# A change to a kernel

A Trainium2 kernel in Tile. Each change is traced through the code before it is run; then its result is given, and at the end why.

## The inputs

From the reference program:

~~~python
kernel_name = 'mk_seq_postln_d1_jaxref_r2_72dee5'
_drawn_inputs = setup_inputs
def setup_inputs(seed: int=0):
    np.random.seed(seed)
    _w = jnp.asarray
    def _L0_attn_setup():
        import jax, jax.numpy as jnp
        import numpy as np
        D_MODEL = 512
        NUM_HEADS = 16
        B, S = (1, 2048)
        key = jax.random.key(seed)
        kx, kq, kk, kv, ko = jax.random.split(key, 5)
        std = (1.0 / D_MODEL) ** 0.5
        def trunc(k):
            return std * jax.random.truncated_normal(k, -3.0, 3.0, (D_MODEL, D_MODEL), dtype=jnp.float32)
        return {'x': jax.random.normal(kx, (B, S, D_MODEL), dtype=jnp.float32), 'W_Q': trunc(kq), 'W_K': trunc(kk), 'W_V': trunc(kv), 'W_O': trunc(ko)}
    _L0_attn_in = _L0_attn_setup()
    def _L0_ffn_setup():
        import jax, jax.numpy as jnp
        import numpy as np
        B, S, D, E = (2, 1024, 512, 8)
        key = jax.random.key(seed)
        ks = jax.random.split(key, 5)
        x = jax.random.normal(ks[0], (B, S, D), dtype=jnp.float32)
        router_w = jax.random.normal(ks[1], (E, D), dtype=jnp.float32) * 0.02
        router_b = jnp.zeros((E,), dtype=jnp.float32)
        expert_w = jax.random.normal(ks[2], (E, D, D), dtype=jnp.float32) * 0.02
        expert_b = jnp.zeros((E, D), dtype=jnp.float32)
        return {'x': x, 'router_w': router_w, 'router_b': router_b, 'expert_w': expert_w, 'expert_b': expert_b}
    _L0_ffn_in = _L0_ffn_setup()
    _d = {'L0_attn_x': _L0_attn_in['x'], 'L0_attn_W_Q': _L0_attn_in['W_Q'], 'L0_attn_W_K': _L0_attn_in['W_K'], 'L0_attn_W_V': _L0_attn_in['W_V'], 'L0_attn_W_O': _L0_attn_in['W_O'], 'L0_ffn_router_w': _L0_ffn_in['router_w'], 'L0_ffn_router_b': _L0_ffn_in['router_b'], 'L0_ffn_expert_w': _L0_ffn_in['expert_w'], 'L0_ffn_expert_b': _L0_ffn_in['expert_b']}
    _x0 = _d['L0_attn_x']
    _d['L0_attn_x'] = jax.random.normal(jax.random.fold_in(jax.random.key(seed), 1), (8, 1024, 512), dtype=_x0.dtype)
    del _x0
    return _d
def setup_inputs(seed=0):
    import zlib
    import numpy as np
    out = dict(_drawn_inputs(seed))
    spreads = {'L0_ffn_router_b': (0.0, 0.1), 'L0_ffn_expert_b': (0.0, 0.347)}
    factors = {}
    for name, (base, spread) in spreads.items():
        noise = np.random.default_rng([zlib.crc32(name.encode()), seed]).standard_normal(out[name].shape)
        drawn = base * np.exp(spread * noise) if base else spread * noise
        out[name] = jnp.asarray(drawn.astype(out[name].dtype))
    for name, factor in factors.items():
        out[name] = (out[name] * factor).astype(out[name].dtype)
    return out
~~~

## The kernel

This version passes the check below.

~~~python
import math
from contextlib import ExitStack
import concourse.bass as bass
import concourse.tile as tile
from concourse import mybir
from concourse._compat import with_exitstack
from concourse.masks import make_identity
F32 = mybir.dt.float32
BF16 = mybir.dt.bfloat16
I32 = mybir.dt.int32
AF = mybir.ActivationFunctionType
ALU = mybir.AluOpType
AX = mybir.AxisListType
PSUM = bass.MemoryType.PSUM
DRAM = bass.MemoryType.DRAM
P = 128
HD = 32
NSEG = 2
EPS = 1e-5
MASKED = -1e30
ROW = 128
@with_exitstack
def attn_moe_kernel(ctx: ExitStack, tc: tile.TileContext, x, xT, wqT, wkT, wvT, woT, rwT, rb, ewT, eb, out):
    nc = tc.nc
    B, S, D = x.shape
    E = rwT.shape[1]
    NH = D // HD
    NK = D // P
    HG = P // HD
    NQT = S // P
    TT = B * NQT
    TSEG = TT // NSEG
    SEG = TSEG * P
    BSEG = B // NSEG
    NTILE = (SEG + E * (P - 1)) // P
    NTOK = B * S
    scale = 1.0 / math.sqrt(HD)
    const = ctx.enter_context(tc.tile_pool(name="const", bufs=1))
    dram = ctx.enter_context(tc.tile_pool(name="dram", bufs=1, space=DRAM))
    ps_s = ctx.enter_context(tc.tile_pool(name="ps_s", bufs=3, space=PSUM))
    ps_1 = ctx.enter_context(tc.tile_pool(name="ps_1", bufs=1, space=PSUM))
    ps_v = ctx.enter_context(tc.tile_pool(name="ps_v", bufs=1, space=PSUM))
    def bank(name):
        return ps_1.tile([P, 512], F32, tag="bank", name=name)
    ident = const.tile([P, P], F32, name="ident")
    make_identity(nc, ident)
    ident_b = const.tile([P, P], BF16, name="ident_b")
    make_identity(nc, ident_b)
    before = const.tile([P, P], F32, name="before")
    nc.gpsimd.memset(before, 1.0)
    nc.gpsimd.affine_select(
        out=before, in_=before, compare_op=ALU.is_gt, fill=0.0, base=0,
        pattern=[[1, P]], channel_multiplier=-1,
    )
    ones = const.tile([P, P], F32, name="ones")
    nc.gpsimd.memset(ones, 1.0)
    eps = const.tile([P, 1], F32, name="eps")
    nc.gpsimd.memset(eps, EPS)
    rev_i = const.tile([P, E], I32, name="rev_i")
    nc.gpsimd.iota(rev_i, pattern=[[-1, E]], base=E, channel_multiplier=0)
    rev = const.tile([P, E], F32, name="rev")
    nc.vector.tensor_copy(rev, rev_i)
    first_i = const.tile([P, NTILE], I32, name="first_i")
    nc.gpsimd.iota(first_i, pattern=[[P, NTILE]], base=0, channel_multiplier=0)
    first = const.tile([P, NTILE], F32, name="first")
    nc.vector.tensor_copy(first, first_i)
    tok_i = const.tile([P, TT], I32, name="tok_i")
    nc.gpsimd.iota(tok_i, pattern=[[P, TT]], base=0, channel_multiplier=1)
    tok = const.tile([P, TT], F32, name="tok")
    nc.vector.tensor_copy(tok, tok_i)
    empty_i = const.tile([P, NTILE], I32, name="empty_i")
    nc.gpsimd.iota(empty_i, pattern=[[1, NTILE]], base=NTOK, channel_multiplier=NTILE)
    empty = const.tile([P, NTILE, 2], F32, name="empty")
    nc.gpsimd.memset(empty, 0.0)
    nc.vector.tensor_copy(empty[:, :, 0], empty_i)
    rw_sb = const.tile([P, NK, E], F32, name="rw_sb")
    nc.scalar.dma_start(out=rw_sb, in_=rwT.rearrange("(k p) e -> p k e", p=P))
    rb_sb = const.tile([P, E], F32, name="rb_sb")
    nc.scalar.dma_start(out=rb_sb, in_=rb.to_broadcast([P, E]))
    logits = const.tile([P, TT, E], F32, name="logits")
    big = const.tile([P, E, NK, D], F32, name="big")
    x1_seg = [dram.tile([SEG, D], F32, name=f"x1_{s}", tag=f"x1_{s}") for s in range(NSEG)]
    slots = [dram.tile([NTILE * P, ROW], F32, name=f"slots_{s}", tag=f"slots_{s}") for s in range(NSEG)]
    records = [t.rearrange("(j p) c -> p j c", p=P)[:, :, 0:2] for t in slots]
    for s in range(NSEG):
        nc.scalar.dma_start(out=records[s], in_=empty)
    route_p = ctx.enter_context(tc.tile_pool(name="route", bufs=1))
    rec = [None] * NSEG
    gat = [None] * NSEG
    sca = [None] * NSEG
    exp_of = [None] * NSEG
    def tile3(name, shape, dt=F32):
        return route_p.tile(shape, dt, tag=name, name=name)
    def route(s):
        v = {}
        sh, sht = [P, TSEG, E], [P, NTILE, E]
        lg = logits[:, s * TSEG : (s + 1) * TSEG, :]
        def weights():
            v["top"] = top = tile3("r_top", [P, TSEG])
            nc.vector.tensor_reduce(top, lg, AX.X, ALU.max)
            v["pr"] = pr = tile3("r_pr", sh)
            nc.vector.tensor_tensor(pr, lg, top.unsqueeze(2).to_broadcast(sh), ALU.subtract)
            nc.scalar.activation(pr, pr, AF.Exp)
        def records_of_tokens():
            top, pr = v["top"], v["pr"]
            den = tile3("r_den", [P, TSEG])
            nc.vector.tensor_reduce(den, pr, AX.X, ALU.add)
            nc.vector.reciprocal(den, den)
            nc.vector.tensor_tensor(pr, pr, den.unsqueeze(2).to_broadcast(sh), ALU.mult)
            v["token"] = token = tile3(f"r_token{s}", [P, 2 * TSEG + ROW - 2])
            nc.vector.memset(token[:, 2 * TSEG :], 0.0)
            token2 = token[:, : 2 * TSEG].rearrange("p (t c) -> p t c", c=2)
            nc.vector.tensor_copy(token2[:, :, 0], tok[:, s * TSEG : (s + 1) * TSEG])
            nc.vector.tensor_reduce(top, pr, AX.X, ALU.max)
            nc.vector.tensor_copy(token2[:, :, 1], top)
        def one_hot():
            top, pr = v["top"], v["pr"]
            oh = tile3("r_oh", sh)
            nc.vector.tensor_tensor(oh, pr, top.unsqueeze(2).to_broadcast(sh), ALU.is_equal)
            nc.vector.tensor_tensor(oh, oh, rev.unsqueeze(1).to_broadcast(sh), ALU.mult)
            nc.vector.tensor_reduce(top, oh, AX.X, ALU.max)
            v["hot"] = hot = tile3("r_hot", sh)
            nc.vector.tensor_tensor(
                hot, rev.unsqueeze(1).to_broadcast(sh), top.unsqueeze(2).to_broadcast(sh), ALU.is_equal
            )
        def ranks():
            n = TSEG * E
            hot2 = v["hot"].rearrange("p t e -> p (t e)")
            ps = bank(f"rank_ps_{s}")
            nc.tensor.matmul(ps[:, :n], lhsT=before, rhs=hot2, start=True, stop=True)
            nc.tensor.matmul(ps[:, n : 2 * n], lhsT=ones, rhs=hot2, start=True, stop=True)
            both = tile3("r_both", [P, 2, TSEG, E])
            nc.vector.tensor_copy(both.rearrange("p a t e -> p (a t e)"), ps[:, : 2 * n])
            v["rank"], v["each"] = both[:, 0], both[:, 1]
        def running_sums():
            run = [tile3("r_run0", sh), tile3("r_run1", sh)]
            src, step, i = v["each"], 1, 0
            while step < TSEG:
                dst = run[i % 2]
                nc.vector.tensor_copy(dst[:, :step, :], src[:, :step, :])
                nc.vector.tensor_tensor(
                    dst[:, step:, :], src[:, step:, :], src[:, : TSEG - step, :], ALU.add
                )
                src, step, i = dst, step * 2, i + 1
            v["src"] = src
        def ends():
            cnt_i = tile3("r_cnt_i", [P, E], I32)
            nc.vector.tensor_scalar_add(cnt_i, v["src"][:, TSEG - 1, :], float(P - 1))
            nc.vector.tensor_scalar(
                cnt_i, cnt_i, 7, 7, ALU.logical_shift_right, ALU.logical_shift_left
            )
            cnt = tile3("r_cnt", [P, E])
            nc.vector.tensor_copy(cnt, cnt_i)
            v["end"] = end = tile3("r_end", [P, E])
            nc.vector.tensor_copy(end, cnt)
            for e in range(1, E):
                nc.vector.tensor_tensor(end[:, e : e + 1], end[:, e : e + 1], end[:, e - 1 : e], ALU.add)
            v["base"] = base = tile3("r_base", [P, E])
            nc.vector.tensor_tensor(base, end, cnt, ALU.subtract)
        def slot_of_each():
            pos = tile3("r_pos3", sh)
            nc.vector.tensor_tensor(pos, v["src"], v["each"], ALU.subtract)
            nc.vector.tensor_tensor(pos, pos, v["rank"], ALU.add)
            nc.vector.tensor_tensor(pos, pos, v["base"].unsqueeze(1).to_broadcast(sh), ALU.add)
            nc.vector.tensor_tensor(pos, pos, v["hot"], ALU.mult)
            slot = tile3("r_slot", [P, TSEG])
            nc.vector.tensor_reduce(slot, pos, AX.X, ALU.add)
            v["slot_i"] = slot_i = tile3(f"r_slot_i{s}", [P, TSEG], I32)
            nc.vector.tensor_copy(slot_i, slot)
        def scatter(t0):
            for t in range(t0, t0 + 2):
                nc.gpsimd.indirect_dma_start(
                    out=slots[s][:, :],
                    out_offset=bass.IndirectOffsetOnAxis(ap=v["slot_i"][:, t : t + 1], axis=0),
                    in_=v["token"][:, 2 * t : 2 * t + ROW],
                    in_offset=None,
                    bounds_check=P * NTILE - 1,
                    oob_is_err=True,
                )
        def experts_of_tiles():
            past = tile3("r_past", sht)
            nc.vector.tensor_tensor(
                past, first.unsqueeze(2).to_broadcast(sht), v["end"].unsqueeze(1).to_broadcast(sht), ALU.is_ge
            )
            ex = tile3("r_ex", [P, NTILE])
            nc.vector.tensor_reduce(ex, past, AX.X, ALU.add)
            exp_of[s] = tile3(f"r_ex_i{s}", [P, NTILE], I32)
            nc.vector.tensor_scalar_min(exp_of[s], ex, float(E - 1))
        def fetch_records():
            rec[s] = tile3(f"r_rec{s}", [P, NTILE, 2])
            nc.sync.dma_start(out=rec[s], in_=records[s])
        def rows():
            sca[s] = tile3(f"r_sca{s}", [P, NTILE], I32)
            nc.vector.tensor_copy(sca[s], rec[s][:, :, 0])
            gat[s] = tile3(f"r_gat{s}", [P, NTILE], I32)
            nc.vector.tensor_scalar(
                gat[s], rec[s][:, :, 0], -float(s * SEG), float(SEG - 1), ALU.add, ALU.min
            )
        def wait():
            pass
        return (
            [weights, wait, records_of_tokens, one_hot, ranks, running_sums, ends, slot_of_each]
            + [lambda t0=t0: scatter(t0) for t0 in range(0, TSEG, 2)]
            + [experts_of_tiles, wait, wait, wait, fetch_records, wait, wait, wait, rows]
        )
    AHEAD = 4
    class experts:
        def __init__(self, st):
            pool = lambda name, bufs: st.enter_context(tc.tile_pool(name=name, bufs=bufs))
            self.gp, self.fp, bp = pool("gather", AHEAD + 3), pool("ffn", 3), pool("bias", 1)
            eb_sb = bp.tile([E, D], F32, name="eb_sb")
            nc.sync.dma_start(out=eb_sb, in_=eb.rearrange("a (e o) -> (a e) o", e=E))
            eb_parts = bp.tile([E, 3, D], BF16, name="eb_parts")
            self.bias = bp.tile([3, E, D], BF16, name="bias")
            self.ones = bp.tile([3, P], BF16, name="bias_ones")
            nc.vector.memset(self.ones, 1.0)
            for i in range(3):
                nc.vector.tensor_copy(eb_parts[:, i], eb_sb)
                if i < 2:
                    nc.vector.tensor_tensor(eb_sb, eb_sb, eb_parts[:, i], ALU.subtract)
                nc.sync.dma_start(out=self.bias[i : i + 1], in_=eb_parts[:, i])
            self.got, self.turned, self.y, self.normed = {}, {}, {}, {}
        def step(self, todo, i):
            if i == 0:
                for a in range(AHEAD):
                    self.fetch(*todo[a])
                self.turn(*todo[0])
            if i + AHEAD < len(todo):
                self.fetch(*todo[i + AHEAD])
            if i + 1 < len(todo):
                self.turn(*todo[i + 1])
            if i < len(todo):
                self.times(*todo[i])
            if i:
                self.store(*todo[i - 1])
            if i < len(todo):
                self.norm(*todo[i])
        def fetch(self, s, j):
            g = self.gp.tile([P, D], F32, tag="g", name=f"g_{s}_{j}")
            nc.gpsimd.indirect_dma_start(
                out=g,
                out_offset=None,
                in_=x1_seg[s][:, :],
                in_offset=bass.IndirectOffsetOnAxis(ap=gat[s][:, j : j + 1], axis=0),
                bounds_check=SEG - 1,
                oob_is_err=True,
            )
            e = nc.values_load(
                exp_of[s][0:1, j : j + 1],
                engines=[mybir.EngineType.PE],
                min_val=0,
                max_val=E - 1,
                skip_runtime_bounds_check_because="a count of at most E, cut to E - 1",
            )
            self.got[s, j] = g, e
        def turn(self, s, j):
            g, _ = self.got[s, j]
            t_ps = bank(f"gT_ps_{s}_{j}")
            for k in range(NK):
                nc.tensor.transpose(t_ps[:, k * P : (k + 1) * P], g[:, k * P : (k + 1) * P], ident)
            gT = self.fp.tile([P, NK, P], F32, tag="gT", name=f"gT_{s}_{j}")
            nc.scalar.copy(gT.rearrange("p k t -> p (k t)"), t_ps)
            self.turned[s, j] = gT
        def times(self, s, j):
            _, e = self.got[s, j]
            gT = self.turned.pop((s, j))
            self.y[s, j] = y_ps = ps_s.tile([P, 2, 512], F32, tag="s", name=f"y_{s}_{j}")[:, 0]
            nc.tensor.matmul(
                y_ps, lhsT=self.ones, rhs=self.bias[:, bass.ds(e, 1), :].rearrange("p a o -> p (a o)"),
                start=True, stop=False,
            )
            for k in range(NK):
                nc.tensor.matmul(
                    y_ps, lhsT=gT[:, k, :],
                    rhs=big[:, bass.ds(e, 1), k, :].rearrange("p a o -> p (a o)"),
                    start=False, stop=(k == NK - 1),
                )
        def norm(self, s, j):
            (g, _), y_ps = self.got.pop((s, j)), self.y.pop((s, j))
            h = self.fp.tile([P, D], F32, tag="y", name=f"yh_{s}_{j}")
            nc.vector.scalar_tensor_tensor(h, y_ps, rec[s][:, j, 1:2], g, ALU.mult, ALU.add)
            stats = self.fp.tile([P, 6], F32, tag="stats", name=f"ystats_{s}_{j}")
            nc.vector.bn_stats(stats, h)
            mv = self.fp.tile([P, 2], F32, tag="mv", name=f"ymv_{s}_{j}")
            nc.vector.bn_aggr(mv, stats)
            rstd = self.fp.tile([P, 1], F32, tag="rstd", name=f"yrstd_{s}_{j}")
            nc.scalar.activation(rstd, mv[:, 1:2], AF.Sqrt, bias=eps)
            self.normed[s, j] = h, mv, rstd
        def store(self, s, j):
            h, mv, rstd = self.normed.pop((s, j))
            nc.vector.reciprocal(rstd, rstd)
            nc.vector.tensor_scalar(h, h, mv[:, 0:1], rstd, ALU.subtract, ALU.mult)
            nc.gpsimd.indirect_dma_start(
                out=out,
                out_offset=bass.IndirectOffsetOnAxis(ap=sca[s][:, j : j + 1], axis=0),
                in_=h,
                in_offset=None,
                bounds_check=NTOK - 1,
                oob_is_err=False,
            )
    def attention():
        with ExitStack() as st:
            pool = lambda name, bufs: st.enter_context(tc.tile_pool(name=name, bufs=bufs))
            wp, hp, cp, work, small = pool("w", 1), pool("h", 5), pool("ctx", 6), pool("work", 1), pool("small", 4)
            NRAW = 7
            st2 = ExitStack()
            pool2 = lambda name, bufs: st2.enter_context(tc.tile_pool(name=name, bufs=bufs))
            vp, prob, raw = pool2("v", 1), pool2("prob", 4), pool2("raw", NRAW)
            NG = NH // HG
            NC = S // 512
            NP = B * NG
            HALF = NQT // 2
            w_sb = {name: big[:, i] for i, name in enumerate(("wq", "wk", "wv"))}
            w_sb["wo"] = wp.tile([P, NK, D], F32, name="wo")
            ewT_todo = list(range(E))
            def load_expert(i):
                ewT_todo.remove(i)
                nc.sync.dma_start(out=big[:, i], in_=ewT[i].rearrange("(k p) o -> p k o", p=P))
            ones_b = const.tile([P, P], BF16, name="ones_b")
            nc.gpsimd.memset(ones_b, 1.0)
            wide_mask = const.tile([P, 640], BF16, name="wide_mask")
            nc.gpsimd.memset(wide_mask, 0.0)
            nc.gpsimd.affine_select(
                out=wide_mask[:, 512:], in_=wide_mask[:, 512:], compare_op=ALU.is_ge, fill=-MASKED,
                base=0, pattern=[[-1, P]], channel_multiplier=1,
            )
            parts = const.tile([P, NQT, HG, HD], BF16, name="parts")
            nc.gpsimd.memset(parts, 0.0)
            rwx = const.tile([P, NK, HD], F32, name="rwx")
            nc.gpsimd.memset(rwx, 0.0)
            rwc = const.tile([P, NK, HD], F32, name="rwc")
            nc.gpsimd.memset(rwc, 0.0)
            power = const.tile([P, HALF], F32, name="power")
            nc.gpsimd.memset(power, -0.5)
            fold = const.tile([P, E], F32, name="fold")
            nc.vector.tensor_tensor(fold, ident[:, 0:E], ident[:, HD : HD + E], ALU.add)
            for k in range(2, NK):
                nc.vector.tensor_tensor(fold, fold, ident[:, k * HD : k * HD + E], ALU.add)
            xT_sb, Q, K, V, H, MV, ctxT, mT = {}, {}, {}, {}, {}, {}, {}, {}
            def load_w(name, w, k0=0, k1=NK):
                nc.sync.dma_start(
                    out=w_sb[name][:, k0:k1], in_=w.rearrange("(k p) o -> p k o", p=P)[:, k0:k1]
                )
            def load_x(b, c, k0=0, k1=NK):
                xT_sb[b, c] = big[:, 3 + c]
                nc.sync.dma_start(
                    out=xT_sb[b, c][:, k0:k1],
                    in_=xT[b].rearrange("(k p) s -> p k s", p=P)[:, k0:k1, c * 512 : c * 512 + 512],
                )
            def halves(name, mm, after, get=bank):
                cell = {}
                def first():
                    cell["ps"] = get(name)
                    for k in range(NK // 2):
                        mm(cell["ps"], k)
                def second():
                    for k in range(NK // 2, NK):
                        mm(cell["ps"], k)
                    after(cell["ps"])
                return first, second
            def project_qk(n, c, name, get=bank):
                b, g = divmod(n, NG)
                dst = Q if name == "wq" else K
                if c == 0:
                    at = 2 * (name == "wk")
                    dst[n] = big[:, 5 + n % 3, at : at + 2, :].rearrange("p k t -> p (k t)")
                cols = slice(c * 512, c * 512 + 512)
                def mm(ps, k):
                    nc.tensor.matmul(
                        ps, lhsT=w_sb[name][:, k, g * P : (g + 1) * P], rhs=xT_sb[b, c][:, k, :],
                        start=(k == 0), stop=(k == NK - 1),
                    )
                def after(ps):
                    if name == "wq":
                        nc.vector.tensor_scalar_mul(dst[n][:, cols], ps, -scale)
                    else:
                        nc.vector.tensor_copy(dst[n][:, cols], ps)
                return halves(f"ps_{name}_{n}_{c}", mm, after, get)
            v_free = list(range(NQT + HALF))
            v_slot = {}
            def project_v(b, i):
                c, o = divmod(i * P, 512)
                def after(ps):
                    v_slot[b, i] = v_free.pop(0)
                    V[b, i] = vp.tile([P, D], F32, tag=f"V{v_slot[b, i]}", name=f"V_{b}_{i}")
                    nc.vector.tensor_copy(V[b, i], ps)
                return halves(
                    f"psv_{b}_{i}",
                    lambda ps, k: nc.tensor.matmul(
                        ps, lhsT=xT_sb[b, c][:, k, o : o + P], rhs=w_sb["wv"][:, k, :],
                        start=(k == 0), stop=(k == NK - 1),
                    ),
                    after,
                )
            def part(qt, c0, c1, at=0, to=0):
                return qt, c0, c1, at, to + c0
            m_units = [[part(2, 0, 384), part(0, 0, 128, 384, 384)], [part(4, 0, 512)]]
            m_units += [[part(4, 512, 640), part(1, 0, 256, 128, 640)]]
            m_units += [[part(5, 0, 384)], [part(5, 384, 768)], [part(6, 0, 448)], [part(6, 448, 896)]]
            m_units += [[part(3, 0, 512)], [part(7, 0, 512)], [part(7, 512, 1024)]]
            assert S == 1024 and sum(c1 - c0 for us in m_units for _, c0, c1, _, _ in us) == P * 36
            NU = len(m_units)
            low, lowA, sums, raws = {}, {}, {}, {}
            rows_todo, rows_at, logged, split = [], {}, {}, {}
            def maxima(n, u):
                if u == 0:
                    low[n] = small.tile([P, NQT, HG], F32, tag="low", name=f"low_{n}")
                    lowA[n] = small.tile([P, NQT, HG], F32, tag="lowA", name=f"lowA_{n}")
                    sums[n] = small.tile([P, NQT, HG], F32, tag="sums", name=f"sums_{n}")
                tiles = [ps_s.tile([P, 2, 512], F32, tag="s", name=f"m_{n}_{u}_{pr}") for pr in range(2)]
                for qt, c0, c1, at, _ in m_units[u]:
                    for h in range(HG):
                        r = slice(h * HD, h * HD + HD)
                        nc.tensor.matmul(
                            tiles[h // 2][:, h % 2, at : at + c1 - c0], lhsT=Q[n][r, qt * P : (qt + 1) * P],
                            rhs=K[n][r, c0:c1], start=True, stop=True,
                        )
                for h in range(HG):
                    if m_units[u][0][1] == 0:
                        raws[n, h] = raw.tile([P, S], F32, tag="raw", name=f"raw_{n}_{u}_{h}")
                    for qt, c0, c1, at, to in m_units[u]:
                        w, last = c1 - c0, c1 == (qt + 1) * P
                        least = low[n] if last else lowA[n]
                        nc.vector.tensor_tensor_reduce(
                            out=raws[n, h][:, to : to + w], in0=tiles[h // 2][:, h % 2, at : at + w],
                            in1=wide_mask[:, 640 - w :] if last else wide_mask[:, :w],
                            scale=1.0, scalar=lowA[n][:, qt, h : h + 1] if c0 else -MASKED,
                            op0=ALU.add, op1=ALU.min, accum_out=least[:, qt, h : h + 1],
                        )
                        if last:
                            rows_todo.append((n, qt, h, raws[n, h], to - c0))
            credit = [0.0]
            def exp_sums(t):
                room = NRAW - (HG if m_units[(t + 1) % NU][0][1] == 0 else 0)
                credit[0] = min(credit[0], 0) + P * 36 * HG / NU
                while rows_todo:
                    held = len({id(r[3]) for r in rows_todo})
                    if credit[0] <= 0 and held <= room:
                        break
                    n, qt, h, a, to = rows_todo.pop(0)
                    w = (qt + 1) * P
                    credit[0] -= w
                    nc.scalar.activation(
                        a[:, to : to + w], a[:, to : to + w], AF.Exp, scale=-1.0, bias=low[n][:, qt, h : h + 1],
                        accum_out=sums[n][:, qt, h : h + 1],
                    )
                    if (qt, h) == (NQT - 1, HG - 1):
                        nc.scalar.activation(sums[n], sums[n], AF.Ln)
                        logged[n] = t
            def split_maxima(n):
                t = sums[n]
                nc.vector.tensor_tensor(t, t, low[n], ALU.subtract)
                nc.vector.tensor_copy(parts[:, :, :, 0], t)
                for i in range(1, 3):
                    nc.vector.tensor_tensor(t, t, parts[:, :, :, i - 1], ALU.subtract)
                    nc.vector.tensor_copy(parts[:, :, :, i], t)
            def turn_maxima(n):
                assert split[n]
                t_ps = ps_1.tile([P, S], BF16, tag="bank", name=f"mT_ps_{n}")
                for qt in range(NQT):
                    nc.tensor.transpose(
                        t_ps[:, qt * P : (qt + 1) * P], parts[:, qt].rearrange("p h d -> p (h d)"), ident_b
                    )
                mT[n] = small.tile([P, S], BF16, tag="mT", bufs=2, name=f"mT_{n}")
                nc.vector.tensor_copy(mT[n], t_ps)
            s_units = [(0, (0,)), (0, (1,)), (0, (2, 3))]
            s_units += [(1, js) for js in ((0,), (6, 7), (1,), (5,), (2,), (3,), (4,))]
            assert len(s_units) == NU
            p_sb, acc = {}, {}
            def blocks(u):
                c, js = s_units[u]
                at = 0
                for j in js:
                    q0 = max(c * 512, j * P)
                    yield j, q0, c * 512 + 512 - q0, at
                    at += c * 512 + 512 - q0
            def exps(n, u):
                c, js = s_units[u]
                tiles = [ps_s.tile([P, 2, 512], F32, tag="s", name=f"s_{n}_{u}_{pr}") for pr in range(2)]
                for j, q0, w, at in blocks(u):
                    for h in range(HG):
                        r = slice(h * HD, h * HD + 3)
                        nc.tensor.matmul(
                            tiles[h // 2][:, h % 2, at : at + w], lhsT=ones_b[r, :], rhs=mT[n][r, q0 : q0 + w],
                            start=True, stop=False,
                        )
                    for h in range(HG):
                        r = slice(h * HD, h * HD + HD)
                        nc.tensor.matmul(
                            tiles[h // 2][:, h % 2, at : at + w], lhsT=K[n][r, j * P : (j + 1) * P],
                            rhs=Q[n][r, q0 : q0 + w], start=False, stop=True,
                        )
                wide = at + w
                for pr in range(2):
                    p = prob.tile([P, 2, 512], F32, tag="p", name=f"p_{n}_{u}_{pr}")
                    nc.scalar.activation(p[:, :, :wide], tiles[pr][:, :, :wide], AF.Exp, scale=-1.0)
                    for j, q0, w, at in blocks(u):
                        if j * P >= c * 512:
                            nc.gpsimd.affine_select(
                                out=p[:, :, at : at + P], in_=p[:, :, at : at + P], compare_op=ALU.is_ge,
                                fill=0.0, base=0, pattern=[[0, 2], [1, P]], channel_multiplier=-1,
                            )
                    p_sb[n, u, pr] = p
            def values(n, u):
                b, g = divmod(n, NG)
                c, js = s_units[u]
                first, last = u in (0, 3), u in (2, NU - 1)
                if first:
                    acc[n] = ps_v.tile([P, 512], F32, tag="pv", name=f"pv_{n}_{c}")
                ps = [p_sb.pop((n, u, pr)) for pr in range(2)]
                for j, q0, w, at in blocks(u):
                    for h in range(HG):
                        ch = (g * HG + h) * HD
                        nc.tensor.matmul(
                            acc[n][h * HD : h * HD + HD, 512 - w :], lhsT=V[b, j][:, ch : ch + HD],
                            rhs=ps[h // 2][:, h % 2, at : at + w], start=first, stop=last and j == js[-1],
                        )
                    if g == NG - 1 and c == NC - 1:
                        v_free.append(v_slot.pop((b, j)))
                if last:
                    if c == 0:
                        ctxT[n] = cp.tile([P, S], F32, tag="ctx", name=f"ctx_{n}")
                    nc.vector.tensor_copy(ctxT[n][:, c * 512 : c * 512 + 512], acc.pop(n))
            def fetch_h(b, qt):
                if (b, qt) not in H and qt < NQT:
                    H[b, qt] = hp.tile([P, D], F32, tag="h", name=f"h_{b}_{qt}")
                    nc.sync.dma_start(out=H[b, qt], in_=x[b, qt * P : (qt + 1) * P, :])
            rstd = {}
            later = []
            def output(b, qt, get=bank):
                def after(o_ps):
                    h = H[b, qt]
                    nc.vector.tensor_tensor(h, o_ps, h, ALU.add)
                    if qt == 0:
                        MV[b] = small.tile([P, NQT, 2], F32, tag="mv", name=f"mv_{b}")
                        rstd[b] = small.tile([P, NQT], F32, tag="rstd", name=f"rstd_{b}")
                    stats = small.tile([P, 6], F32, tag="stats", name=f"stats_{b}_{qt}")
                    nc.vector.bn_stats(stats, h)
                    nc.vector.bn_aggr(MV[b][:, qt, :], stats)
                    q0 = qt - HALF + 1
                    if q0 % HALF == 0:
                        r = rstd[b][:, q0 : qt + 1]
                        nc.vector.tensor_scalar_add(r, MV[b][:, q0 : qt + 1, 1], EPS)
                        nc.gpsimd.tensor_tensor(r, r, power[:, :HALF], ALU.pow)
                        later.extend(lambda q=q: normalize(b, q) for q in range(q0, qt + 1))
                first, second = halves(
                    f"o_{b}_{qt}",
                    lambda ps, k: nc.tensor.matmul(
                        ps, lhsT=ctxT[b * NG + k][:, qt * P : (qt + 1) * P], rhs=w_sb["wo"][:, k, :],
                        start=(k == 0), stop=(k == NK - 1),
                    ),
                    after, get,
                )
                def fetch_and_first():
                    fetch_h(b, qt)
                    fetch_h(b, qt + 1)
                    first()
                return fetch_and_first, second
            def normalize(b, qt):
                h, t = H.pop((b, qt)), b * NQT + qt
                nc.vector.tensor_scalar(
                    h, h, MV[b][:, qt, 0:1], rstd[b][:, qt : qt + 1], ALU.subtract, ALU.mult
                )
                s, ts = divmod(t, TSEG)
                nc.sync.dma_start(out=x1_seg[s][ts * P : (ts + 1) * P, :], in_=h)
                if qt == NQT - 1:
                    later.append(lambda: finish_logits(b))
            def center_router():
                ps = bank("rw_mean")
                for k in range(NK):
                    nc.tensor.matmul(ps[:, :E], lhsT=ones, rhs=rw_sb[:, k, :], start=(k == 0), stop=(k == NK - 1))
                mean = small.tile([P, E], F32, tag="rw_mean", bufs=1, name="rw_mean_sb")
                nc.vector.tensor_scalar_mul(mean, ps[:, :E], 1.0 / D)
                for k in range(NK):
                    nc.vector.tensor_tensor(rwx[:, k, :E], rw_sb[:, k, :], mean, ALU.subtract)
            def router_of_ctx(k):
                cell = {}
                def turn():
                    t_ps = bank(f"woT_ps_{k}")
                    for o in range(NK):
                        nc.tensor.transpose(
                            t_ps[:, o * P : (o + 1) * P], w_sb["wo"][:, k, o * P : (o + 1) * P], ident
                        )
                    cell["t"] = hp.tile([P, D], F32, tag="h", name=f"woT_{k}")
                    nc.vector.tensor_copy(cell["t"], t_ps)
                def times():
                    ps = bank(f"rwc_ps_{k}")
                    for o in range(NK):
                        nc.tensor.matmul(
                            ps[:, :E], lhsT=cell["t"][:, o * P : (o + 1) * P], rhs=rwx[:, o, :E],
                            start=(o == 0), stop=(o == NK - 1),
                        )
                    nc.vector.tensor_copy(rwc[:, k, :E], ps[:, :E])
                return [turn, times]
            L = {}
            def logits_x(b, c, get=bank):
                ps = get(f"lx_{b}_{c}")
                for k in range(NK):
                    nc.tensor.matmul(
                        ps[k * HD : (k + 1) * HD, :], lhsT=rwx[:, k, :], rhs=xT_sb[b, c][:, k, :],
                        start=True, stop=True,
                    )
                L[b, c] = work.tile([P, 512], F32, tag=f"l{c}", name=f"l_{b}_{c}")
                nc.vector.tensor_copy(L[b, c], ps)
            def logits_ctx(b, c, get=bank):
                ps = get(f"lc_{b}_{c}")
                for k in range(NK):
                    nc.tensor.matmul(
                        ps[k * HD : (k + 1) * HD, :], lhsT=rwc[:, k, :],
                        rhs=ctxT[b * NG + k][:, c * 512 : c * 512 + 512], start=True, stop=True,
                    )
                nc.vector.tensor_tensor(L[b, c], ps, L[b, c], ALU.add)
            def turn_logits(b, get=bank):
                ps = get(f"lt_{b}")
                for qt in range(NQT):
                    c, o = divmod(qt * P, 512)
                    nc.tensor.matmul(
                        ps[:, qt * E : (qt + 1) * E], lhsT=L[b, c][:, o : o + P], rhs=fold, start=True, stop=True
                    )
                nc.vector.tensor_copy(
                    logits[:, b * NQT : (b + 1) * NQT, :].rearrange("p t e -> p (t e)"), ps[:, : NQT * E]
                )
            def finish_logits(b):
                a, sh = logits[:, b * NQT : (b + 1) * NQT, :], [P, NQT, E]
                nc.vector.tensor_tensor(a, a, rstd[b].unsqueeze(2).to_broadcast(sh), ALU.mult)
                nc.vector.tensor_tensor(a, a, rb_sb.unsqueeze(1).to_broadcast(sh), ALU.add)
                if (b + 1) % BSEG == 0:
                    pieces.extend(route(b // BSEG))
            LEAD = NU + 3
            FREE = (2, NU - 1)
            pieces = []
            free_at = {(NP - 4, 0): [2], (NP - 3, 8): [0, 1, 3, 4]}
            for i in range(3):
                free_at[NP - 3 + i, NU - 1] = [5 + (NP - 3 + i) % 3]
            def maxima_at(t):
                if t < NP * NU:
                    maxima(*divmod(t, NU))
            def after_maxima(t):
                for n in [n for n in logged if logged[n] < t]:
                    del logged[n]
                    split_maxima(n)
                    split[n] = True
            def run_all(fs):
                for f in fs:
                    f()
            def pair_bank(name):
                return ps_s.tile([P, 2, 512], F32, tag="s", name=name)[:, 0]
            for k in range(NK):
                load_x(0, 0, k, k + 1)
                load_w("wq", wqT, k, k + 1)
            load_w("wk", wkT)
            load_x(0, 1)
            load_w("wv", wvT)
            load_w("wo", woT)
            for c in range(NC):
                for name in ("wq", "wk"):
                    run_all(project_qk(0, c, name, pair_bank))
            fill = [project_qk(1, c, name) for c in range(NC) for name in ("wq", "wk")]
            fill += [project_v(0, i) for i in range(NQT)]
            for t in range(LEAD):
                maxima_at(t)
                if fill:
                    run_all(fill.pop(0))
                exp_sums(t)
                after_maxima(t)
                if t == LEAD - 1:
                    center_router()
            turn_maxima(0)
            for n in range(NP):
                b, g = divmod(n, NG)
                fill = []
                if n + 2 < NP:
                    fill += [project_qk(n + 2, c, name) for c in range(NC) for name in ("wq", "wk")]
                if g < 2:
                    if b:
                        fill += [output(b - 1, qt) for qt in range(g * HALF, (g + 1) * HALF)]
                    else:
                        fill += [router_of_ctx(k) for k in range(g * 2, g * 2 + 2)]
                elif b + 1 < B:
                    fill += [project_v(b + 1, i) for i in range((g - 2) * HALF, (g - 1) * HALF)]
                if n == NP - 1:
                    fill = [()] * HALF + [output(b, qt) for qt in range(HALF)]
                side, end = {}, {}
                if g == 0 and b:
                    side[2] = lambda: logits_ctx(b - 1, 0)
                    end[5] = lambda: logits_ctx(b - 1, 1)
                    end[8] = lambda: turn_logits(b - 1)
                if g == 1:
                    side[2] = lambda: logits_x(b, 0)
                    end[5] = lambda: logits_x(b, 1)
                if n + 1 < NP:
                    side[NU - 1] = lambda: turn_maxima(n + 1)
                for u in range(NU):
                    t = n * NU + u + LEAD
                    maxima_at(t)
                    f = fill.pop(0) if fill and u not in FREE else ()
                    run_all(f[:1])
                    if u in side:
                        side[u]()
                    exps(n, u)
                    exp_sums(t)
                    run_all(f[1:])
                    if n or u:
                        values(*divmod(n * NU + u - 1, NU))
                    if u in end:
                        end[u]()
                    after_maxima(t)
                    if g == 1 and b + 1 < B and u in (2, 5):
                        load_x(b + 1, (2, 5).index(u))
                    if later:
                        later.pop(0)()
                    if pieces:
                        pieces.pop(0)()
                    if (n, u) in free_at:
                        for i in free_at[n, u]:
                            load_expert(i)
                assert not fill or n == NP - 1
            values(NP - 1, NU - 1)
            st2.close()
            moe = experts(st)
            for c in range(NC):
                logits_ctx(B - 1, c, pair_bank)
            for qt in range(HALF, NQT):
                run_all(output(B - 1, qt, pair_bank))
                if later:
                    later.pop(0)()
            turn_logits(B - 1, pair_bank)
            assert not ewT_todo
            todo = [(s, j) for s in range(NSEG) for j in range(NTILE)]
            for i in range(len(todo)):
                assert i + AHEAD != NTILE or not pieces
                moe.step(todo, i)
                for _ in range(2 if i < NQT or i > NTILE - 2 * NQT else 1):
                    if later or pieces:
                        (later or pieces).pop(0)()
            moe.step(todo, len(todo))
    with tc.manual_schedule():
        attention()
def kernel(L0_attn_x, L0_attn_W_Q, L0_attn_W_K, L0_attn_W_V, L0_attn_W_O,
           L0_ffn_router_w, L0_ffn_router_b, L0_ffn_expert_w, L0_ffn_expert_b):
    import numpy as np
    import concourse.bacc as bacc
    from concourse.bass_utils import run_bass_kernel_spmd
    x = np.asarray(L0_attn_x)
    ew = np.asarray(L0_ffn_expert_w)
    arrays = {
        "x": x,
        "xT": x.transpose(0, 2, 1),
        "wqT": np.asarray(L0_attn_W_Q).T,
        "wkT": np.asarray(L0_attn_W_K).T,
        "wvT": np.asarray(L0_attn_W_V).T,
        "woT": np.asarray(L0_attn_W_O).T,
        "rwT": np.asarray(L0_ffn_router_w).T,
        "rb": np.asarray(L0_ffn_router_b).reshape(1, -1),
        "ewT": ew.transpose(0, 2, 1),
        "eb": np.asarray(L0_ffn_expert_b).reshape(1, -1),
    }
    nc = bacc.Bacc("TRN2", target_bir_lowering=False, num_devices=1)
    ins, args = {}, []
    for name, a in arrays.items():
        a = np.ascontiguousarray(a)
        ins[f"in_{name}"] = a
        args.append(nc.dram_tensor(f"in_{name}", a.shape, mybir.dt.from_np(a.dtype), kind="ExternalInput").ap())
    b, s, d = x.shape
    args.append(nc.dram_tensor("out_0", (b * s, d), F32, kind="ExternalOutput").ap())
    with tile.TileContext(nc) as tc:
        attn_moe_kernel(tc, *args)
    r = run_bass_kernel_spmd(nc, [ins], core_ids=[0])
    return r.results[0]["out_0"].reshape(b, s, d)
~~~

## The check

Each version is built for the chip and then run in the instruction-level simulator with its race detector on. The run must end, and the outputs must be finite and agree with the reference within bounds. A version can fail by a data race, a semaphore race, a deadlock, NaN or inf, wrong values, a read of memory that it has not written, or a refusal by the build. The simulator fills memory that was never written with NaN and refuses most reads of bytes that still belong to an earlier tile. Tile gives a tile its slot at its first write; tiles of one tag take their slots in the order in which the code first writes them, while other ready work may be reordered; a deadlock over slots is found when the kernel is built.

## Change 1, to the kernel above

~~~diff
--- before.py
+++ after.py
@@ -627,7 +627,7 @@
                 if (b + 1) % BSEG == 0:
                     pieces.extend(route(b // BSEG))
             LEAD = NU + 3
-            FREE = (2, NU - 1)
+            FREE = (3, 4, NU - 2, NU - 1)
             pieces = []
             free_at = {(NP - 4, 0): [2], (NP - 3, 8): [0, 1, 3, 4]}
             for i in range(3):
@@ -643,6 +643,9 @@
             def run_all(fs):
                 for f in fs:
                     f()
+            def half():
+                if fill:
+                    run_all(fill.pop(0))
             def pair_bank(name):
                 return ps_s.tile([P, 2, 512], F32, tag="s", name=name)[:, 0]
             for k in range(NK):
@@ -679,32 +682,34 @@
                 elif b + 1 < B:
                     fill += [project_v(b + 1, i) for i in range((g - 2) * HALF, (g - 1) * HALF)]
                 if n == NP - 1:
-                    fill = [()] * HALF + [output(b, qt) for qt in range(HALF)]
-                side, end = {}, {}
+                    fill = [((), ())] * HALF + [output(b, qt) for qt in range(HALF)]
+                fill = [[f] if f else [] for fs in fill for f in fs]
+                free = FREE if len(fill) == 2 * NU - len(FREE) else range(len(fill) - NU, NU)
+                if len(fill) <= NU or n == NP - 1:
+                    free = ()
+                end = {}
                 if g == 0 and b:
-                    side[2] = lambda: logits_ctx(b - 1, 0)
-                    end[5] = lambda: logits_ctx(b - 1, 1)
-                    end[8] = lambda: turn_logits(b - 1)
+                    end[2] = lambda: logits_ctx(b - 1, 0)
+                    end[4] = lambda: logits_ctx(b - 1, 1)
+                    end[6] = lambda: turn_logits(b - 1)
                 if g == 1:
-                    side[2] = lambda: logits_x(b, 0)
+                    end[1] = lambda: logits_x(b, 0)
                     end[5] = lambda: logits_x(b, 1)
                 if n + 1 < NP:
-                    side[NU - 1] = lambda: turn_maxima(n + 1)
+                    end[NU - 1] = lambda: turn_maxima(n + 1)
                 for u in range(NU):
                     t = n * NU + u + LEAD
                     maxima_at(t)
-                    f = fill.pop(0) if fill and u not in FREE else ()
-                    run_all(f[:1])
-                    if u in side:
-                        side[u]()
+                    half()
                     exps(n, u)
                     exp_sums(t)
-                    run_all(f[1:])
+                    if u not in free:
+                        half()
                     if n or u:
                         values(*divmod(n * NU + u - 1, NU))
+                    after_maxima(t)
                     if u in end:
                         end[u]()
-                    after_maxima(t)
                     if g == 1 and b + 1 < B and u in (2, 5):
                         load_x(b + 1, (2, 5).index(u))
                     if later:
~~~

### Trace

1. The diff, hunk by hunk.
 - `FREE` becomes `(3, 4, 8, 9)`; it decides which units run only one half of a fill job.
 - `half()` pops one entry of `fill`.
 - `fill` is flattened to single halves; `free` is chosen per head group; `n == 31` gets eight empty halves first.
 - `side` is gone: `logits_ctx` moves to ends 2 and 4, `turn_logits` to end 6, `logits_x` to ends 1 and 5, `turn_maxima` to end 9. All use tag "bank" of `ps_1`, one slot.
 - The unit body: one half before `exps`, one after unless free, then `values`, `after_maxima`, `end`, `load_x`, `later`, `pieces`.

2. Facts: NU=10, B=8, NG=4, NP=32, HALF=4. Fill entries: four `project_qk` plus four `output` or `project_v` give 16 halves; n=0 and n=1 have four plus two router jobs, 12 halves; n=28 and 29 have 16; n=30 has none; n=31 has 8 empty plus 8 real.

3. Names: `half` closes over `fill`, a local of `attention` that is rebound at each n, so it sees the current list. `[[f] if f else [] ...]` turns `()` into an empty list, and `run_all` accepts both. The lambdas read `n` and `b` inside the same n. No binding fails.

4. For 16 halves: `2 * NU - len(FREE)` = 16, so free is (3,4,8,9). u0: h0,h1; u1: h2,h3; u2: h4,h5; u3: h6; u4: h7; u5: h8,h9; u6: h10,h11; u7: h12,h13; u8: h14; u9: h15. All 16 are used. The bank is held open past the end of u3 and u8 only. For 12 halves: free is range(2,10). u0: h0,h1; u1: h2,h3; then h4..h11 in u2..u9. Open at the end of u2 (h4) and u4 (h6). Router halves h8..h11 each take and evacuate their own bank, so none stays open.

5. Does any `end` take the one bank slot while a job is half done? That would block PE ahead of the second half. g=0: ends 2, 4, 6 follow h5, h7, h11, all closing halves. g=1 with 16: ends 1 and 5 follow h3 and h9, closed. n=1 with 12: end 1 follows h3, end 5 follows h7, closed. End 9 follows h15 or h11, closed; for n=30 nothing is open. The counts close this suspicion.

6. Can `pieces` take the bank in u3 or u8? Only `ranks` in `route` calls `bank`. Route 0 starts from `finish_logits(3)`. In n=17 `output(3, 7)` ends with h15 at u9, adding normalizes 4..7. They pop at (17,u9), (18,u0), (18,u1), (18,u2); the last appends `finish_logits`, popped at (18,u3). The same unit then pops `weights`; u4 wait, u5 `records_of_tokens`, u6 `one_hot`, u7 `ranks`. In n=18, u7 has run h12 and h13, so the bank is closed, and h14 comes in u8. No leftover in `later` shifts this: batch 3's first four normalizes pop at (16,u9) and (17,u0..u2). Route 1 is popped in the expert phase, where no halves are split.

7. xT overwrite: does `load_x(b+1, 0)` at u2 of g=1 overtake a reader? Readers of `big[:, 3]` are `project_qk(n+2, 0)` in h0..h3 (u0,u1) and `logits_x(b, 0)` at end 1, all earlier. For `big[:, 4]` the readers are h4..h7, done at u4, or at the head of u5 for n=1, and `logits_x(b, 1)` at end 5, written before the load in the same unit. Tile orders each load behind those reads.

8. Q and K: `maxima(n+2, 0)` is at n*10+u+13 = (n+2)*10, so u=7. h7 ends at u4, or u5 for n=0,1. The destination `big[:, 5 + (n+2)%3]` belonged to n-1, whose last `exps` is before n begins.

9. Expert loads: `big[:, 2]` loads at (28,0); last `wv` use is h15 of n=27. `big` 0,1,3,4 load at (29,8); last `project_qk` is h7 at u4 and `logits_x(7, 1)` at u5. Slots 7, 5, 6 load at (29..31, u9) after that unit's `exps`. Every reader is written first.

10. `turn_maxima(n+1)` after `after_maxima`: could split n+2 overwrite `parts` first? `maxima(n+1, 9)` is at u6 of n, and `maxima(n+2, 9)` only at u6 of n+1, so split n+2 cannot occur by (n,9). `assert split[n]` was already met before `after_maxima` at u9 with the same credit arithmetic, so it still holds. `mT[n+1]` is copied before `exps(n+1, 0)`; with two slots it replaces `mT[n-1]`, already read.

11. V slots: in g=3 `project_v` pops at h9 (u5), h11 (u6), h13 (u7), h15 (u9), each before that unit's `values`. `values(n, 3)` in iteration 4 frees j=0; iteration 5 frees 6 and 7; iteration 6 frees 1; iteration 7 frees 5. Before the pops `v_free` holds 1, 2, 2, and more at u9. It is never empty at a pop.

12. H slots, five: h0..h4 are fetched at u5..u8 of g=0. Normalizes 0..3 are written at u9 and u0..u2 of g=1; h5 is fetched at u5 of g=1. ctx slots, six: tile 4b+2 is first written at unit 3 of g=2, after `output(b-1, 7)` at u9 of g=1. Both waits point to earlier instructions.

13. n=31: empties fill u0..u3; outputs 0..3 run in u4..u7. They read `ctxT[31]` columns 0..511, which `values(31, 2)` writes in iteration 3, one unit before. Normalizes pop at u7,u8,u9, one remains; the tail pops it at qt 4, and after qt 7 three normalizes remain, the count the earlier schedule also gives (two left over, popped at qt 4 and 5). The assertion on `pieces` sees the same timing.

14. Logits: end 2 needs the last ctx of batch b-1, whose c=1 part is written at (4b,u0). `L[b-1, c]` is read by `turn_logits` at end 6, before `logits_x(b, c)` rewrites the tag in g=1. `turn_logits` at end 6 precedes `finish_logits` by more than a head group.

15. Split accumulation: h6 at u3 and h7 at u4 have `exps`, `values` and `maxima` between them, in other banks. The Trainium skill's PSUM page says a `first_mm` clears only the bits of its own 2 KiB bank and quadrants, so the partial sum survives. No new operand kind appears.

16. Weighing: no access lost its writer or order. The riskiest is the single "bank" slot held open across units 3 and 8; the `FREE` count and `ranks` landing on u7 close it. The forecast is a pass.

Verdict before the run: it passes the check (chance of passing: 93 in 100).

### Result

The version passed the check. It also gave the right result on a Trainium2 chip.

## Why change 1 passed

A near version deadlocked:

~~~text
DeadlockException: Deadlock detected!
Tile lx_0_1_1247 (needed by I-1248, InstMatmult from kernel.py::599) is waiting for a slot of tag 'bank' of pool 'ps_1' (bufs=1); all of that tag's slots are held by ps_wk_3_1_1211.
If the tiles on a line above must be live at the same time, raise bufs= for their tag or give some of them another tag.
  line 771, in kernel: with tile.TileContext(nc) as tc:
~~~

From that version to this one:

~~~diff
--- before.py
+++ after.py
@@ -695,5 +695,5 @@
                 if g == 1:
                     end[1] = lambda: logits_x(b, 0)
-                    end[4] = lambda: logits_x(b, 1)
+                    end[5] = lambda: logits_x(b, 1)
                 if n + 1 < NP:
                     end[NU - 1] = lambda: turn_maxima(n + 1)
~~~

`ps_1` has `bufs=1`, so tag "bank" has one slot. A `fill` job from `halves` holds it from `first` until `after` has read it. Another `bank` call may stand only where no job is half done.

The tightest place is n=1. Its `fill` holds four `project_qk` and two `router_of_ctx` jobs, 12 halves, so `free` is `range(len(fill) - NU, NU)`, that is 2 to 9. Units 0 and 1 run two halves each, later units one. Unit 4 runs the first half of the fourth `project_qk` (wk, c=1, head group 3), and the head of unit 5 runs its second.

`end[5] = lambda: logits_x(b, 1)` is written after that second half. With `end[4]`, the call falls between the two. The message says exactly this: `lx_0_1_1247` waits for 'bank', held by `ps_wk_3_1_1211`. The release depends on matmuls queued behind the blocked one.

With 16 halves, unit 4 ends on h7 and is closed, so only the 12-half count makes `end[4]` fail. The other `bank` users in `end`, and the first `ranks`, also meet a closed job: `end[1]` after h3, ends 2, 4 and 6 after h5, h7 and h11, `end[NU - 1]` after the last half, and `ranks` in unit 7 of n=18. The rule comes from the code and the message.

The trace in hindsight. The forecast was right. Steps 4 and 5 decided it: they count 12 halves for n=1, find "Open at the end of u2 (h4) and u4 (h6)", and place "end 5 follows h7, closed". The near version's message confirms that count. Step 16 is incomplete: it names the slot "held open across units 3 and 8" as the riskiest access and leaves out unit 4 of n=1, where the near version broke. The passing build settles the doubts over slot deadlocks in steps 5, 6, 11 and 12. The simulator run settles the buffer-order doubts of steps 7 to 10 for the checker, and the chip run gave the right result.

To carry over. When a change moves a user of a one-slot PSUM tag among jobs that hold the slot across two halves, list the halves per unit for every length of the work list, the shortest included. Check that each such call falls after a closing half.
